# A change to a kernel

A Trainium2 kernel in raw Bass. Each change is traced through the code before it is run; then its result is given, and at the end why.

## The inputs

From the reference program:

~~~python
kernel_name = 'mk_dlrm_tower_d1_rec_r8_6dd591'
~~~

The reference program's inputs, by name, type and shape:

~~~text
dense_ctx: float32 [2048, 16]
ids: int32 [2048, 39]
tbl_0: float32 [1000, 16]
tbl_1: float32 [1000, 16]
tbl_2: float32 [1250, 16]
tbl_3: float32 [125000, 16]
tbl_4: float32 [1250, 16]
tbl_5: float32 [1000, 16]
tbl_6: float32 [1250, 16]
tbl_7: float32 [1000, 16]
tbl_8: float32 [12500, 16]
tbl_9: float32 [1000, 16]
tbl_10: float32 [1000, 16]
tbl_11: float32 [1250, 16]
tbl_12: float32 [12500, 16]
tbl_13: float32 [1250, 16]
tbl_14: float32 [1000, 16]
tbl_15: float32 [12500, 16]
tbl_16: float32 [125000, 16]
tbl_17: float32 [125000, 16]
tbl_18: float32 [12500, 16]
tbl_19: float32 [12500, 16]
tbl_20: float32 [125000, 16]
tbl_21: float32 [125000, 16]
tbl_22: float32 [1000, 16]
tbl_23: float32 [12500, 16]
tbl_24: float32 [12500, 16]
tbl_25: float32 [125000, 16]
tbl_26: float32 [125000, 16]
tbl_27: float32 [12500, 16]
tbl_28: float32 [125000, 16]
tbl_29: float32 [1250, 16]
tbl_30: float32 [12500, 16]
tbl_31: float32 [12500, 16]
tbl_32: float32 [1000, 16]
tbl_33: float32 [1000, 16]
tbl_34: float32 [125000, 16]
tbl_35: float32 [12500, 16]
tbl_36: float32 [125000, 16]
tbl_37: float32 [1250, 16]
tbl_38: float32 [125000, 16]
W_top1: float32 [208, 512]
b_top1: float32 [512]
W_top2: float32 [512, 256]
b_top2: float32 [256]
W_top3: float32 [256, 1]
L0_rec_W0: float32 [1521, 128]
L0_rec_W1: float32 [2496, 128]
~~~

## The kernel

This version passes the check below. Parts that the changes do not touch are left out, as marked.

~~~python
import concourse.bass as bass
from concourse import mybir
from contextlib import ExitStack
P = 128
B = 2048
F = 39
D = 16
L = 128
H = L // 2
TILES = B // P
HALVES = 2
UNITS = TILES * HALVES
DH = D // HALVES
C = DH * P
BANK = 512
SH = 3
ROWS0 = SH * F
PRODUCTS0 = ((0, 0), (1, 0), (0, 1), (1, 1), (0, 2), (1, 2))
STEPS0 = len(PRODUCTS0) + 1
TURNED = (0, 17)
EXTRA = (63, 72)
HALF_A = ((11, 49), (29, 15))
HALF_B = ((29, 10), (1, 39), (8, 15))
HROWS = P // 2
RING = 60
ROWS = 3 * (P // 3)
PAIRS = DH // 2
RING_ROWS = SH * (2 * SH) + ROWS
FQ = 9
STEPS1 = 2 + 2 * FQ
LAYS = 1 + FQ
STEPS = STEPS0 + STEPS1
SPLIT0 = (1, 4)
HALF1 = 12
SPLIT1 = (2, 3, 7, 8, 9, 13, 14)
WHOLE0 = tuple(s for s in range(STEPS0) if s not in SPLIT0)
WHOLE1 = tuple(s for s in range(STEPS1) if s not in SPLIT1)
ORDER0 = SPLIT0 + WHOLE0
AFTER = (0, 1, 3, 5, 7, 9, 11)
NZ = 4
NS = 3
NX = 6
M1, M2 = 512, 256
K1, K2 = M1 // P, M2 // P
CH = B // BANK
CHUNKS = (0, 2, 1, 3)
DENSE = 16
QUAD = P // 4
HOT_GROUPS = (4, 2)
HOT_BITS = (3, 3, 4, 4)
HOT_F = 4
HOT = HOT_F * len(HOT_BITS)
HOT_TILES = len(HOT_GROUPS)
HOT_COL = [sum(HOT_F * D << b for b in HOT_BITS[:q]) for q in range(len(HOT_BITS) + 1)]
FP = mybir.dt.float32
FR = mybir.dt.float32r
U32 = mybir.dt.uint32
ALU = mybir.AluOpType
ACT = mybir.ActivationFunctionType
AX = mybir.AxisListType
def turn_before(u):
    return 13 if u == 0 else 2
def lay_parts(n):
    return sum(2 if k % LAYS == 0 else 4 for k in range(n % NX, n + 1, NX))
def gathers(t):
    return F - (HOT_F * HOT_GROUPS[t] if t < HOT_TILES else 0)
def quad_step(m, k):
    q = 2 * (m - 1) + k
    return 1 + q + (1 + q >= HALF1)
def lay_part(s):
    return divmod(s - (s > HALF1) + 1, 2) if s else (0, 0)
def hot_no(t, q):
    return sum(HOT_GROUPS[:t]) + q
def at0(u, s):
    return s if u == 0 else STEPS0 + STEPS * (u - 1) + AFTER[s] + 1 + s
def at1(u, s):
    return STEPS0 + STEPS * u + s + (sum(a < s for a in AFTER) if u < UNITS - 1 else 0)
WHOLE_AT = sorted([at0(u, s) for u in range(UNITS) for s in WHOLE0] + [at1(u, s) for u in range(UNITS) for s in WHOLE1])
SPLIT_AT = sorted([at0(u, s) for u in range(UNITS) for s in SPLIT0] + [at1(u, s) for u in range(UNITS) for s in SPLIT1])
WHOLE_NO = {place: n for n, place in enumerate(WHOLE_AT)}
HALF_AT = {at0(u, STEPS0 - 1) for u in range(UNITS)} | {at1(u, HALF1) for u in range(UNITS)}
RING_AT = {at0(u, s) for u in range(UNITS) for s in range(STEPS0 - 1)}
SPLIT_NO = {place: n for n, place in enumerate(SPLIT_AT)}
def shape_of(place):
    half = place in HALF_AT
    return ROWS if place in RING_AT else P, BANK if half else C
def tower(nc, ids, tables, hot_ids, hot_tables, hot_consts, ident_in, dense_t, w0_a, w0_b, w1_whole, w1_split, top, top_small, y):
    ctx = ExitStack()
    with ctx:
        def sb(name, shape, dt=FP):
            return ctx.enter_context(nc.sbuf_tensor(name, shape, dt))
        loop = ExitStack()
        def sb_loop(name, shape):
            return loop.enter_context(nc.sbuf_tensor(name, shape, FP))
        def sem(name):
            return ctx.enter_context(nc.semaphore(name))
        x_rows = nc.dram_tensor("x_rows", [UNITS, RING, C], FP, kind="Internal").ap()
# ... lines 98 to 108 left out
        h_pair = sb("h_pair", [P, C])
# ... lines 110 to 128 left out
        h_quad = [[sb_loop(f"h_quad{n}_{k}", [P, C]) for k in range(2)] for n in range(2)]
# ... lines 130 to 139 left out
        hid1_lo = [sb(f"hid1_lo{n}", [P, 2 * C], FR) for n in range(2)]
        def half(t, u):
            return t[:, (u % 2) * C:(u % 2 + 1) * C]
        base = [bases[:, c * C:(c + 1) * C] for c in range(2)]
# ... lines 144 to 156 left out
        def lay(u, m):
            n = (LAYS * u + m) % NX
            return x_lay[:, n * C:(n + 1) * C]
# ... lines 160 to 172 left out
        psA = ctx.enter_context(nc.psum_tensor("psA", [P, 2 * C], FP))
        psB = ctx.enter_context(nc.psum_tensor("psB", [P, 2 * C], FP))
# ... lines 175 to 204 left out
        part_kept = sem("part_kept")
        ring_kept = sem("ring_kept")
        x_kept = sem("x_kept")
        x_stored = sem("x_stored")
        base_loaded = [sem(f"base{n}_loaded") for n in range(2)]
        more_loaded = [sem(f"more{n}_loaded") for n in range(3)]
        half_a_loaded = sem("half_a_loaded")
        half_b_loaded = sem("half_b_loaded")
        lay_loaded = [sem(f"lay_loaded{n}") for n in range(NX)]
        last_loaded = sem("last_loaded")
        h_pair_made = sem("h_pair_made")
        h_half_made = sem("h_half_made")
        h_quad_made = [sem(f"h_quad_made{n}") for n in range(2)]
        z_made = sem("z_made")
        z_used = sem("z_used")
        z_hi_made = sem("z_hi_made")
        z_lo_made = sem("z_lo_made")
        relu0_done = sem("relu0_done")
        relu1_done = sem("relu1_done")
        sum_step = sem("sum_step")
        sum0_done = sem("sum0_done")
        sum1_done = sem("sum1_done")
        top_hi_made = sem("top_hi_made")
        top_lo_made = sem("top_lo_made")
        feat_hi_made = sem("feat_hi_made")
# ... lines 230 to 239 left out
        def hot_out(t, q):
            if t:
                return psB[:, C + q * BANK:C + (q + 1) * BANK]
            ps, first = (psB, HOT_COL[q]) if q < 3 else (psA, 0)
            return ps[:, first:first + HOT_COL[q + 1] - HOT_COL[q]]
        def stored(u, n):
            return x_rows[u, :, :].rearrange("g (q n b) -> n g q b", n=2, b=P)[n]
        def side(n):
            return x_side[n * RING:(n + 1) * RING, :].rearrange("g (q b) -> g q b", b=P)
        block = ctx.enter_context(nc.Block())
        @block.sync
        def _(sp):
            def ring(u, first, rows):
                x = x_rows[u, first:first + rows // SH, :]
                return bass.AP(x.tensor, x.offset, [[C, rows // SH], [C, SH], [1, C]])
            def load_base(u, c):
                if u >= 1:
                    sp.wait_ge(z_made, at0(u - 1, 4 + c) + 1)
                src = x_rows[u, TURNED[c]:TURNED[c] + F, :].unsqueeze(1).to_broadcast([F, SH, C])
                sp.dma_start(base[c][0:ROWS0, :], src).then_inc(base_loaded[c], 16)
                sp.dma_start(base[c][ROWS0:ROWS, :], ring(u, EXTRA[c] // SH, ROWS - ROWS0)).then_inc(base_loaded[c], 16)
            def load_more(u, t):
                if u >= 1:
                    sp.wait_ge(z_made, at0(u - 1, 2 * t + 1) + 1)
                sp.dma_start(more[t][0:ROWS, :], ring(u, SH * t, ROWS)).then_inc(more_loaded[t], 16)
            def load_halves(u):
                if u >= 1:
                    sp.wait_ge(z_made, at0(u - 1, STEPS0 - 1) + 1)
                for dst, loaded, runs in ((half_a, half_a_loaded, HALF_A), (half_b, half_b_loaded, HALF_B)):
                    p = 0
                    for f, rows in runs:
                        src = x_rows[u, f:f + rows, :]
                        for n in range(2):
                            sp.dma_start(dst[n * HROWS + p:n * HROWS + p + rows, :],
                                         src[:, n * BANK:(n + 1) * BANK]).then_inc(loaded, 16)
                        p += rows
            def load_lay(u, m):
                n = LAYS * u + m
                if n >= NX:
                    pu, pm = divmod(n - NX, LAYS)
                    sp.wait_ge(z_made, at1(pu, quad_step(pm, 1) if pm else 0) + 1)
                reps = H if m == 0 else QUAD
                for a in range(P // reps):
                    row = 4 * FQ + a if m == 0 else 4 * (m - 1) + a
                    src = x_rows[u, row:row + 1, :].to_broadcast([reps, C])
                    sp.dma_start(lay(u, m)[a * reps:(a + 1) * reps, :], src).then_inc(lay_loaded[n % NX], 16)
            def load_last(u):
                if u >= 1:
                    sp.wait_ge(z_made, at1(u - 1, HALF1) + 1)
                for n in range(2):
                    src = x_rows[u, F - 1:F, n * BANK:(n + 1) * BANK].to_broadcast([H, BANK])
                    sp.dma_start(x_last[n * H:(n + 1) * H, :], src).then_inc(last_loaded, 16)
            def body(u):
                more_follow = 0 < u < UNITS - 2
                load_lay(u, 6)
                load_lay(u, 7)
                load_lay(u, 8)
                load_lay(u, 9)
                if u + 1 < UNITS:
                    load_lay(u + 1, 0)
                if more_follow:
                    sp.wait_ge(x_stored, 32 * (u + 2) + 32)
                    load_base(u + 2, 0)
                    load_more(u + 2, 0)
                    load_more(u + 2, 1)
                if u + 1 < UNITS:
                    load_lay(u + 1, 1)
                if more_follow:
                    load_base(u + 2, 1)
                    load_more(u + 2, 2)
                if u + 1 < UNITS:
                    load_last(u + 1)
                    load_lay(u + 1, 2)
                if more_follow:
                    load_halves(u + 2)
                if u + 1 < UNITS:
                    for m in range(3, 6):
                        load_lay(u + 1, m)
                if u == 0:
                    sp.wait_ge(x_stored, 32 * 2 + 32)
                    load_base(2, 0)
                    load_more(2, 0)
                    load_base(2, 1)
                    load_more(2, 1)
                    load_more(2, 2)
                    load_halves(2)
            sp.dma_start(ids_all[:, 0:1, :], ids[:, 0:1, :].bitcast(U32)).then_inc(ids_loaded, 16)
            sp.dma_start(hot_row[0], hot_ids[0].bitcast(U32)).then_inc(hot_ids_loaded[0], 16)
            sp.dma_start(hot_const[:, :], hot_consts).then_inc(hot_const_loaded, 16)
            sp.dma_start(hot_row[1], hot_ids[1].bitcast(U32)).then_inc(hot_ids_loaded[1], 16)
            sp.dma_start(ids_all[:, 1:TILES, :], ids[:, 1:TILES, :].bitcast(U32)).then_inc(ids_rest_loaded, 16)
            sp.dma_start(ident[:, :], ident_in).then_inc(ident_loaded, 16)
            sp.wait_ge(hot_tab_loaded[1], 16)
            sp.dma_start(w0_raw_a, w0_a).then_inc(w0_loaded, 16)
            sp.dma_start(w0_raw_b, w0_b).then_inc(w0_loaded, 16)
            sp.dma_start(w1_raw, w1_split).then_inc(w1_raw_loaded, 16)
            sp.dma_start(w1[:, :, :], w1_whole).then_inc(w1_loaded, 16)
            sp.dma_start(small[:, :], top_small).then_inc(small_loaded, 16)
            sp.dma_start(feat_d[0:H, 0:B // 2], dense_t[0]).then_inc(dense_loaded, 16)
            sp.dma_start(feat_d[H:P, B // 2:B], dense_t[1]).then_inc(dense_loaded, 16)
            def store_x(u):
                sp.wait_ge(x_kept, u + 1)
                for n in range(2):
                    sp.dma_start(stored(u, n), side(n)).then_inc(x_stored, 16)
            store_x(0)
            sp.wait_ge(x_stored, 32)
            sp.wait_ge(hot_found, hot_no(HOT_TILES, 0))
            load_lay(0, 0)
            load_last(0)
            load_lay(0, 1)
            load_lay(0, 2)
            store_x(1)
            sp.wait_ge(x_stored, 64)
            load_base(1, 0)
            load_more(1, 0)
            load_base(1, 1)
            load_more(1, 1)
            load_lay(0, 3)
            load_more(1, 2)
            load_halves(1)
            load_lay(0, 4)
            load_lay(0, 5)
            for u in range(UNITS):
                body(u)
                if u == UNITS - 2:
                    sp.wait_ge(z_made, at0(UNITS - 1, STEPS0 - 1) + 1)
                    sp.dma_start(bases[:, :], top[:, 0:2 * C]).then_inc(top_loaded, 16)
                    sp.dma_start(w_top[1], top[:, 2 * C:]).then_inc(top_loaded, 16)
            sp.wait_ge(y_kept, CH)
            y_tiles = y.rearrange("(q n b) o -> n o q b", n=2, b=P)
            for n in range(2):
                part = y_row[n].rearrange("o (q b) -> o q b", b=P)
                sp.dma_start(y_tiles[n], part).then_inc(y_stored, 16)
            sp.wait_ge(y_stored, 32)
        @block.gpsimd
        def _(pool):
            pool.wait_ge(ids_loaded, 16)
            for t in range(TILES):
                if t >= 2:
                    pool.wait_ge(spread, 2 * t - 2)
                if t == 1:
                    pool.wait_ge(ids_rest_loaded, 16)
                for f in range(F - gathers(t), F):
                    nc.gpsimd.indirect_dma_start(emb[t % 2][:, f * D:(f + 1) * D], None, tables[f],
                                                 bass.IndirectOffsetOnAxis(ids_all[:, t, f:f + 1], 0)).then_inc(gathered[t % 2], 16)
        @block.tensor
        def _(pe):
            def turn_x(u):
                pe.wait_ge(spread, u + 1)
                if u >= 2:
                    pe.wait_ge(relu0_done, u - 1)
                for q in range(PAIRS):
                    pair = emb_spread[:, 2 * q:2 * q + 2, :].rearrange("p d g -> p (d g)")
                    last = nc.tensor.transpose(half(psA, u)[0:2 * RING, q * P:(q + 1) * P], pair, ident[:, :])
                last.then_inc(x_turned, 1)
            def product(ps, place, k, w, first, last):
                pe.wait_ge(z_made, place + 1)
                for c in range(C // BANK):
                    cs = slice(c * BANK, (c + 1) * BANK)
                    mm = nc.tensor.matmul(ps[:, cs], w[0:k, :], z[WHOLE_NO[place] % NZ][0:k, cs], start=first, stop=last)
                mm.then_inc(z_used, 1)
            def half_product(ps, place, w, last):
                pe.wait_ge(z_made, place + 1)
                for n in range(2):
                    rows = slice(n * HROWS, (n + 1) * HROWS)
                    mm = nc.tensor.matmul(ps[:, n * BANK:(n + 1) * BANK], w[rows, :],
                                          z[WHOLE_NO[place] % NZ][rows, 0:BANK], start=False, stop=last)
                mm.then_inc(z_used, 1)
            def split_product(ps, place, k, w_hi, w_lo, first, last):
                n = SPLIT_NO[place]
# ... lines 410 to 417 left out
                for c in range(C // BANK):
                    cs = slice(c * BANK, (c + 1) * BANK)
                    mm = nc.tensor.matmul(ps[:, cs], w_hi[0:k, :], z_lo[n % NS][0:k, cs], start=False, stop=last)
                mm.then_inc(z_used, 1)
            def step0(u, s):
                if s == 0:
                    pe.wait_ge(x_kept, u + 1)
                if s == STEPS0 - 1:
                    half_product(half(psA, u), at0(u, s), w0[:, ORDER0.index(s), :], True)
                elif s in SPLIT0:
                    n = SPLIT0.index(s)
                    split_product(half(psA, u), at0(u, s), ROWS, w0_hi[:, n, :], w0_lo[:, n, :], s == 0, False)
                else:
                    product(half(psA, u), at0(u, s), ROWS, w0[:, ORDER0.index(s), :], s == 0, False)
            def step1(u, s):
                if s == 0 and u >= 2:
                    pe.wait_ge(relu1_done, u - 1)
                if s == HALF1:
                    half_product(half(psB, u), at1(u, s), w1[:, WHOLE1.index(s), :], False)
                elif s in SPLIT1:
                    n = SPLIT1.index(s)
                    split_product(half(psB, u), at1(u, s), P, w1_hi[:, n, :], w1_lo[:, n, :], s == 0, s == STEPS1 - 1)
                else:
                    product(half(psB, u), at1(u, s), P, w1[:, WHOLE1.index(s), :], s == 0, s == STEPS1 - 1)
            def spread_hot(t, q):
                pe.wait_ge(hot_cast, t + 1)
                if t:
                    pe.wait_ge(hot_read, 3)
                rows = slice(QUAD * q, QUAD * q + HOT_F)
                nc.tensor.matmul((psB if t else psA)[:, q * BANK:(q + 1) * BANK], hot_ones[rows, :], hot_highf[t][rows, :],
                                 start=True, stop=True).then_inc(hot_spread, 1)
            def find_hot(t, q):
                pe.wait_ge(hot_made, hot_no(t, min(q + 1, HOT_GROUPS[t])))
                if t == 0:
                    pe.wait_ge(hot_tab_loaded[q], 16)
                width = D << HOT_BITS[q]
                for n in range(HOT_F):
                    f = HOT_F * q + n
                    mm = nc.tensor.matmul(hot_out(t, q)[:, n * width:(n + 1) * width], hot[t][:, f * P:(f + 1) * P],
                                          hot_tab[:, HOT_COL[q] + n * width:HOT_COL[q] + (n + 1) * width], start=True, stop=True)
                mm.then_inc(hot_found, 1)
# ... lines 459 to 465 left out
            def turn_part(n):
# ... lines 467 to 475 left out
                if n in (3, 5, 6):
                    pe.wait_ge(part_kept, (1, 2, 3)[(3, 5, 6).index(n)])
                if n == 4:
                    pe.wait_ge(ring_kept, 1)
                rows = ROWS if n < 5 else HROWS
                for d in range(DH):
                    last = nc.tensor.transpose(home[0:rows, d * P:(d + 1) * P], src[:, d, :], ident[:, :])
                last.then_inc(part_turned, 1)
            turn_x(0)
# ... lines 485 to 487 left out
            pe.wait_ge(w0_lo_made, 1)
            step0(0, 0)
            turn_part(6)
            for s in range(1, 4):
                step0(0, s)
            pe.wait_ge(part_kept, 6)
            turn_x(1)
            for s in range(4, STEPS0):
                step0(0, s)
            pe.wait_ge(w1_loaded, 16)
            pe.wait_ge(w1_lo_made, 1)
            for u in range(UNITS):
                for s in range(STEPS1):
                    if s == turn_before(u) and u + 2 < UNITS:
                        turn_x(u + 2)
                    step1(u, s)
                    if s in AFTER and u + 1 < UNITS:
                        step0(u + 1, AFTER.index(s))
            def three(ps, w_hi, w_lo, hi, lo, first, last):
                nc.tensor.matmul(ps, w_hi, hi, start=first, stop=False)
                nc.tensor.matmul(ps, w_lo, hi, start=False, stop=False)
                return nc.tensor.matmul(ps, w_hi, lo, start=False, stop=last)
            def top1(i):
                c = CHUNKS[i]
                pe.wait_ge(feat_hi_made, i + 1)
                pe.wait_ge(feat_lo_made, i + 1)
                for m in range(K1):
                    if i:
                        pe.wait_ge(top1_kept, (i - 1) * K1 + m + 1)
                    ms = slice(m * P, (m + 1) * P)
                    for k, (w_hi, w_lo) in enumerate((wt1c, wt1d[2 * c // CH])):
                        cs = slice(k * BANK, (k + 1) * BANK)
                        mm = three(psA[:, m * BANK:(m + 1) * BANK], w_hi[:, ms], w_lo[:, ms],
                                   feat_hi[i % 2][:, cs], feat_lo[i % 2][:, cs], k == 0, k == 1)
                    mm.then_inc(top1_done, 1)
            pe.wait_ge(top_hi_made, 2)
# ... lines 524 to 526 left out
            for i in range(CH):
                if i + 1 < CH:
                    top1(i + 1)
                for k in range(2):
                    pe.wait_ge(hid1_hi_made, 2 * i + k + 1)
                    pe.wait_ge(hid1_lo_made, 2 * i + k + 1)
                    for m in range(K2):
                        if i and k == 0:
                            pe.wait_ge(top2_kept, (i - 1) * K2 + m + 1)
                        for n in range(2):
                            ws = slice((2 * k + n) * M2 + m * P, (2 * k + n) * M2 + (m + 1) * P)
                            cs = slice((2 * k + n) * BANK, (2 * k + n + 1) * BANK)
                            mm = three(psB[:, m * BANK:(m + 1) * BANK], wt2[0][:, ws], wt2[1][:, ws],
                                       hid1_hi[i % 2][:, cs], hid1_lo[i % 2][:, cs], k + n == 0, k + n == 2)
                        if k:
                            mm.then_inc(top2_done, 1)
                if i == 0:
                    pe.wait_ge(relu1_done, UNITS)
                else:
                    pe.wait_ge(y_kept, i)
                for k in range(K2):
# ... lines 548 to 552 left out
        def _(act):
            def spread_x(u):
                t = u // 2
                if t < HOT_TILES:
                    act.wait_ge(hot_kept, hot_no(t + 1, 0))
                act.wait_ge(gathered[t % 2], 16 * sum(gathers(n) for n in range(t % 2, t + 1, 2)))
                if u >= 1:
                    act.wait_ge(x_turned, u)
                for g, count in ((0, F), (F, RING - F)):
                    src = emb[t % 2][:, 0:count * D].rearrange("p (g d) -> p d g", d=D)[:, DH * (u % 2):DH * (u % 2) + DH, :]
                    op = nc.scalar.activation(emb_spread[:, :, g:g + count], src, ACT.Copy)
                op.then_inc(spread, 1)
            def keep_x(u):
                act.wait_ge(x_turned, u + 1)
                if u >= 1:
                    act.wait_ge(x_stored, 32 * u)
                nc.scalar.activation(x_side[:, :], half(psA, u)[0:2 * RING, 0:BANK], ACT.Copy).then_inc(x_kept, 1)
                if u >= 2:
                    act.wait_ge(x_kept, u + 1)
                    for n in range(2):
                        act.dma_start(stored(u, n), side(n)).then_inc(x_stored, 16)
            def relu0(u):
                act.wait_ge(z_used, at0(u, STEPS0 - 1) + 1)
                h = half(psA, u)
                if u >= 1:
                    act.wait_ge(z_made, at1(u - 1, 0) + 1)
                for n in range(2):
                    op = nc.scalar.activation(h_pair[n * H:(n + 1) * H, :], h[0:H, :], ACT.Relu)
                op.then_inc(h_pair_made, 1)
                if u >= 2:
                    act.wait_ge(z_made, at1(u - 2, STEPS1 - 1) + 1)
                for k in range(2):
                    for n in range(4):
                        op = nc.scalar.activation(h_quad[u % 2][k][n * QUAD:(n + 1) * QUAD, :],
                                                  h[k * QUAD:(k + 1) * QUAD, :], ACT.Relu)
                    op.then_inc(h_quad_made[k], 1)
                if u >= 1:
                    act.wait_ge(z_made, at1(u - 1, HALF1) + 1)
                for n in range(2):
                    op = nc.scalar.activation(h_half[n * H:(n + 1) * H, :], h[0:H, n * BANK:(n + 1) * BANK], ACT.Relu)
                op.then_inc(h_half_made, 1)
                if u >= 4:
                    act.wait_ge(sum0_done, u // 4 * 2)
                rows = slice(0, H) if u % 4 >= 2 else slice(H, P)
                nc.scalar.activation(half(r0, u)[rows, :], h[H:P, :], ACT.Relu).then_inc(relu0_done, 1)
            def relu1(u):
                act.wait_ge(z_used, at1(u, STEPS1 - 1) + 1)
                if u >= 2:
                    act.wait_ge(sum1_done, u // 2)
                nc.scalar.activation(half(r1, u), half(psB, u), ACT.Relu).then_inc(relu1_done, 1)
            def high(place):
                k, cols = shape_of(place)
                n = SPLIT_NO[place]
                act.wait_ge(z_made, place + 1)
                if n >= NS:
                    act.wait_ge(z_used, SPLIT_AT[n - NS] + 1)
                nc.scalar.activation(z_hi[n % NS][0:k, 0:cols], z_split[n % NS][0:k, 0:cols], ACT.Copy).then_inc(z_hi_made, 1)
            def body(u):
                for s in range(STEPS1):
                    if s == turn_before(u) - 2 and u + 2 < UNITS:
                        spread_x(u + 2)
                    if s == turn_before(u) + 2 and u + 2 < UNITS:
                        keep_x(u + 2)
                    if s in SPLIT1:
                        high(at1(u, s))
                    if s in AFTER and AFTER.index(s) in SPLIT0 and u + 1 < UNITS:
                        high(at0(u + 1, AFTER.index(s)))
                    if s == 6 and u >= 1:
                        relu1(u - 1)
                    if s == 7 and u == UNITS - 1:
                        act.wait_ge(top_loaded, 32)
                        nc.scalar.activation(w_top_hi[:, 0:2 * C], w_top[0], ACT.Copy).then_inc(top_hi_made, 1)
                        nc.scalar.activation(w_top_hi[:, 2 * C:], w_top[1], ACT.Copy).then_inc(top_hi_made, 1)
                if u + 1 < UNITS:
                    relu0(u + 1)
            act.wait_ge(hot_ids_loaded[0], 16)
            for q in range(len(HOT_BITS)):
                cols = slice(HOT_COL[q], HOT_COL[q + 1])
                act.dma_start(hot_tab[:, cols], hot_tables[:, cols]).then_inc(hot_tab_loaded[q], 16)
            act.wait_ge(w0_made, 1)
            nc.scalar.activation(w0_hi[:, :, :], w0[:, 0:len(SPLIT0), :], ACT.Copy).then_inc(w0_hi_made, 1)
            act.wait_ge(w1_raw_loaded, 16)
            nc.scalar.activation(w1_hi[:, :, :], w1_raw, ACT.Copy).then_inc(w1_hi_made, 1)
            def keep_part(n, dst, home):
                act.wait_ge(part_turned, n + 1)
                nc.scalar.activation(dst, home[0:ROWS, :], ACT.Copy).then_inc(part_kept, 1)
            def keep_half(n, dst, home):
                act.wait_ge(part_turned, n + 1)
                for c in range(2):
                    op = nc.scalar.activation(dst[c * HROWS:(c + 1) * HROWS, :], home[0:HROWS, c * BANK:(c + 1) * BANK], ACT.Copy)
                op.then_inc(part_kept, 1)
            spread_x(0)
            keep_x(0)
            keep_part(0, base[0][0:ROWS, :], half(psA, 1))
            keep_part(2, base[1][0:ROWS, :], half(psB, 1))
            keep_part(3, more[1][0:ROWS, :], half(psA, 1))
            high(at0(0, SPLIT0[0]))
            keep_part(4, more[2][0:ROWS, :], half(psB, 0))
            keep_half(5, half_a, half(psB, 1))
# ... lines 652 to 660 left out
            def feat_high(i):
# ... lines 662 to 672 left out
                nc.scalar.activation(feat_hi[i % 2][:, 0:BANK], feat_c[:, cs], ACT.Copy)
                nc.scalar.activation(feat_hi[i % 2][:, BANK:], feat_d[:, cs], ACT.Copy).then_inc(feat_hi_made, 1)
            def top1_keep(i):
                for m in range(K1):
# ... lines 677 to 709 left out
        def _(dve):
            def make(place, a, b):
                k, cols = shape_of(place)
                if place in SPLIT_NO:
                    n = SPLIT_NO[place]
                    if n >= NS:
                        dve.wait_ge(z_lo_made, n - NS + 1)
                    out = z_split[n % NS]
                else:
                    n = WHOLE_NO[place]
                    if n >= NZ:
                        dve.wait_ge(z_used, WHOLE_AT[n - NZ] + 1)
                    out = z[n % NZ]
                nc.vector.tensor_tensor(out[0:k, 0:cols], a[0:k, 0:cols], b[0:k, 0:cols], ALU.mult).then_inc(z_made, 1)
            def low(place):
                k, cols = shape_of(place)
                n = SPLIT_NO[place]
                dve.wait_ge(z_hi_made, n + 1)
                if n >= NS:
                    dve.wait_ge(z_used, SPLIT_AT[n - NS] + 1)
                nc.vector.tensor_tensor(z_lo[n % NS][0:k, 0:cols], z_split[n % NS][0:k, 0:cols], z_hi[n % NS][0:k, 0:cols].bitcast(FP),
                                        ALU.subtract).then_inc(z_lo_made, 1)
            def step0(u, s):
                if s == STEPS0 - 1:
                    if u == 0:
                        dve.wait_ge(part_kept, 6)
                    else:
                        dve.wait_ge(half_a_loaded, 32 * len(HALF_A) * u)
                        dve.wait_ge(half_b_loaded, 32 * len(HALF_B) * u)
                    make(at0(u, s), half_a, half_b)
                    return
                c, t = PRODUCTS0[s]
                if u == 0:
                    if c == 0 or t == 0:
                        dve.wait_ge(part_kept, c + t + 1 + (t > 0))
                else:
                    if t == 0:
                        dve.wait_ge(base_loaded[c], 32 * u)
                    if c == 0:
                        dve.wait_ge(more_loaded[t], 16 * u)
                make(at0(u, s), base[c], more[t])
            def step1(u, s):
                if s == HALF1:
                    dve.wait_ge(last_loaded, 32 * u + 32)
                    dve.wait_ge(h_half_made, u + 1)
                    make(at1(u, s), h_half, x_last)
                    return
                m, k = lay_part(s)
                n = LAYS * u + m
                if k == 0:
                    dve.wait_ge(lay_loaded[n % NX], 16 * lay_parts(n))
                if s == 0:
                    dve.wait_ge(h_pair_made, u + 1)
                elif m == 1:
                    dve.wait_ge(h_quad_made[k], u + 1)
                make(at1(u, s), h_quad[u % 2][k] if s else h_pair, lay(u, m))
            def low_before(place):
                if place - 1 in SPLIT_NO:
                    low(place - 1)
            def sum_over_d(r, n):
                width = C
                for step in range(3):
                    nc.vector.tensor_tensor(r[:, 0:width], r[:, 0:width], r[:, width:2 * width], ALU.add).then_inc(sum_step, 1)
                    dve.wait_ge(sum_step, 3 * n + step + 1)
                    width //= 2
            def add_last(r, rows, feat, t, done):
                col = t % 2 * (B // 2) + t // 2 * P
                nc.vector.tensor_tensor(feat[rows, col:col + P], r[rows, 0:P], r[rows, P:2 * P], ALU.add).then_inc(done, 1)
            def sum0(q):
                dve.wait_ge(relu0_done, 4 * q + 4)
                sum_over_d(r0, 3 * q + 1)
                add_last(r0, slice(H, P), feat_d, 2 * q, sum0_done)
                add_last(r0, slice(0, H), feat_d, 2 * q + 1, sum0_done)
            def sum1(t):
                dve.wait_ge(relu1_done, 2 * t + 2)
                sum_over_d(r1, t + (t + 1) // 2)
                add_last(r1, slice(0, P), feat_c, t, sum1_done)
            def split_top():
                dve.wait_ge(top_loaded, 32)
                dve.wait_ge(top_hi_made, 2)
                for t, cs in zip(w_top, (slice(0, 2 * C), slice(2 * C, 2 * C + M1))):
                    nc.vector.tensor_tensor(w_top_lo[:, cs], t, w_top_hi[:, cs].bitcast(FP), ALU.subtract).then_inc(top_lo_made, 1)
            def body(u):
                for s in range(STEPS1):
                    step1(u, s)
                    if s == 15 and u == UNITS - 1:
                        split_top()
                    low_before(at1(u, s))
                    if s in AFTER and u + 1 < UNITS:
                        step0(u + 1, AFTER.index(s))
                        low_before(at0(u + 1, AFTER.index(s)))
                    if s == STEPS1 - 2 and u % 2 == 0 and u >= 2:
                        sum1(u // 2 - 1)
                    if s == STEPS1 - 2 and u % 4 == 3:
                        sum0(u // 4)
            def cut_hot(t):
                dve.wait_ge(hot_ids_loaded[t], 16)
                if t:
                    dve.wait_ge(ids_rest_loaded, 16)
                else:
                    dve.wait_ge(ids_loaded, 16)
                for n in range(HOT_GROUPS[t] // 2):
                    b = HOT_BITS[2 * n]
                    rows = slice(n * H, (n + 1) * H)
                    nc.vector.tensor_scalar(hot_high[t][rows, :], hot_row[t][rows, :], b, None, ALU.logical_shift_right)
                    fs = slice(n * HOT // 2, (n + 1) * HOT // 2)
                    op = nc.vector.tensor_scalar(hot_low[:, t, fs], ids_all[:, t, fs], (1 << b) - 1, None, ALU.bitwise_and)
                op.then_inc(hot_cut, 1)
                dve.wait_ge(hot_cut, t + 1)
                rows = slice(0, H * HOT_GROUPS[t] // 2)
                nc.vector.tensor_copy(hot_highf[t][rows, :], hot_high[t][rows, :]).then_inc(hot_cast, 1)
                fs = slice(0, HOT_F * HOT_GROUPS[t])
                nc.vector.tensor_copy(hot_lowf[:, t, fs], hot_low[:, t, fs]).then_inc(hot_masked, 1)
            def mask_hot(t):
                dve.wait_ge(hot_const_loaded, 16)
                dve.wait_ge(hot_masked, 2 * t + 1)
                for n in range(HOT_GROUPS[t] // 2):
                    m = 1 << HOT_BITS[2 * n]
                    low_bits = hot_lowf[:, t, n * HOT // 2:(n + 1) * HOT // 2].unsqueeze(2).to_broadcast([P, HOT // 2, m])
                    each = hot_iota[:, 0:m].unsqueeze(1).to_broadcast([P, HOT // 2, m])
                    op = nc.vector.tensor_tensor(hot_mask[n][:, t, :, :], low_bits, each, ALU.is_equal)
                op.then_inc(hot_masked, 1)
            def make_hot(t, q):
                dve.wait_ge(hot_spread, hot_no(t, q + 1))
                cols = slice(q * BANK, (q + 1) * BANK)
                nc.vector.tensor_scalar(hot[t][:, cols], (psB if t else psA)[:, cols], hot_index, None, ALU.is_equal).then_inc(hot_made, 1)
            def pick_hot(t, q):
                dve.wait_ge(hot_found, hot_no(t, q + 1))
                dve.wait_ge(hot_masked, 2 * t + 2)
                if hot_no(t, q) >= 2:
                    dve.wait_ge(hot_kept, hot_no(t, q) - 1)
                m = 1 << HOT_BITS[q]
                part = hot_part[q % 2][:, 0:HOT_F * m * D].rearrange("p (f d m) -> p f d m", f=HOT_F, m=m)
                found = hot_out(t, q).rearrange("p (f d m) -> p f d m", f=HOT_F, m=m)
                chosen = hot_mask[q // 2][:, t, q % 2 * HOT_F:(q % 2 + 1) * HOT_F, :].unsqueeze(2).to_broadcast([P, HOT_F, D, m])
                nc.vector.tensor_tensor(part, found, chosen, ALU.mult).then_inc(hot_read, 1)
            def keep_hot(t, q):
                dve.wait_ge(hot_read, hot_no(t, q + 1))
                m = 1 << HOT_BITS[q]
                part = hot_part[q % 2][:, 0:HOT_F * m * D].rearrange("p (f d m) -> p f d m", f=HOT_F, m=m)
                rows = emb[t][:, q * HOT_F * D:(q + 1) * HOT_F * D].rearrange("p (f d) -> p f d", f=HOT_F)
                nc.vector.tensor_reduce(rows, part, AX.X, ALU.add).then_inc(hot_kept, 1)
            def choose_hot(t):
                pick_hot(t, 0)
                for q in range(1, HOT_GROUPS[t]):
                    pick_hot(t, q)
                    keep_hot(t, q - 1)
                keep_hot(t, HOT_GROUPS[t] - 1)
# ... lines 858 to 864 left out
            dve.wait_ge(w0_loaded, 32)
            nc.vector.tensor_tensor(w0[:, :, :], w0_raw_a, w0_raw_b, ALU.add).then_inc(w0_made, 1)
            dve.wait_ge(w0_hi_made, 1)
            nc.vector.tensor_tensor(w0_lo[:, :, :], w0[:, 0:len(SPLIT0), :], w0_hi[:, :, :].bitcast(FP),
# ... lines 869 to 876 left out
            def ring_of(first, groups):
                x = emb_spread[:, :, first:first + groups]
                return bass.AP(x.tensor, x.offset, [list(x.ap[0]), [RING, DH], [1, groups], [1, SH]])
            def in_groups(x):
                return x.rearrange("p d (g n) -> p d g n", n=SH)
            def spread_base(c):
                if c == 0:
                    dve.wait_ge(spread, 1)
                x = emb_spread[:, :, TURNED[c]:TURNED[c] + F].unsqueeze(3).to_broadcast([P, DH, F, SH])
                nc.vector.tensor_copy(in_groups(base_spread[c][:, :, 0:ROWS0]), x)
                nc.vector.tensor_copy(in_groups(base_spread[c][:, :, ROWS0:ROWS]),
                                      ring_of(EXTRA[c] // SH, (ROWS - ROWS0) // SH)).then_inc(part_spread, 1)
            def spread_half(c, runs):
                p = 0
                for f, rows in runs:
                    op = nc.vector.tensor_copy(half_spread[c][:, :, p:p + rows], emb_spread[:, :, f:f + rows])
                    p += rows
                op.then_inc(part_spread, 1)
            spread_base(0)
            nc.vector.tensor_copy(in_groups(ring_spread), ring_of(0, RING_ROWS // SH)).then_inc(part_spread, 1)
            spread_base(1)
            spread_half(0, HALF_A)
            spread_half(1, HALF_B)
            dve.wait_ge(part_turned, 2)
            nc.vector.tensor_copy(more[0][0:ROWS, :], half(psB, 0)[0:ROWS, :]).then_inc(ring_kept, 1)
            dve.wait_ge(ring_kept, 1)
            for s in range(STEPS0):
                step0(0, s)
                low_before(at0(0, s))
            for u in range(UNITS):
                body(u)
            def feat_low(i):
                c = CHUNKS[i]
                cs = slice(c * BANK, (c + 1) * BANK)
                dve.wait_ge(feat_hi_made, i + 1)
                if i >= 2:
                    dve.wait_ge(top1_done, (i - 1) * K1)
                hi, lo = feat_hi[i % 2][:, :].bitcast(FP), feat_lo[i % 2]
                nc.vector.tensor_tensor(lo[:, 0:BANK], feat_c[:, cs], hi[:, 0:BANK], ALU.subtract)
                nc.vector.tensor_tensor(lo[:, BANK:], feat_d[:, cs], hi[:, BANK:], ALU.subtract).then_inc(feat_lo_made, 1)
            def hid1_low(i):
                for k in range(2):
                    dve.wait_ge(hid1_hi_made, 2 * i + k + 1)
                    if i >= 2:
                        dve.wait_ge(top2_done, (i - 1) * K2)
                    cs = slice(k * C, (k + 1) * C)
                    nc.vector.tensor_tensor(hid1_lo[i % 2][:, cs], hid1[i % 2][:, cs], hid1_hi[i % 2][:, cs].bitcast(FP),
                                            ALU.subtract).then_inc(hid1_lo_made, 1)
            feat_low(0)
# ... lines 926 to 932 left out
def kernel(**inputs):
# ... lines 934 to 938 left out
    def given(name, value=None):
        a = np.ascontiguousarray(inputs[name] if value is None else value)
        arrays[f"in_{name}"] = a
        return nc.dram_tensor(f"in_{name}", a.shape, mybir.dt.from_np(a.dtype), kind="ExternalInput").ap()
# ... lines 943 to 965 left out
    def ring(r):
        return (r // SH + r % SH) % F
    def rows(s):
        if s == STEPS0 - 1:
            one = [(f + n) % F for f, k in HALF_A for n in range(k)]
            two = [(f + n) % F for f, k in HALF_B for n in range(k)]
            return one, two
        c, t = PRODUCTS0[s]
        one = [(p // SH + TURNED[c]) % F if p < ROWS0 else ring(EXTRA[c] + p - ROWS0) for p in range(ROWS)]
        two = [ring(3 * SH * t + p) for p in range(ROWS)]
        return one, two
# ... lines 977 to 980 left out
        for p, (one, two) in enumerate(zip(*rows(s))):
# ... lines 982 to 1009 left out
    y = nc.dram_tensor("out_y", (B, 1), FP, kind="ExternalOutput").ap()
# ... lines 1011 to 1017 left out
~~~

## The check

Each version is built for the chip and then run in the instruction-level simulator with its race detector on. The run must end, and the outputs must be finite and agree with the reference within bounds. A version can fail by a data race, a semaphore race, a deadlock, NaN or inf, wrong values, a read of memory that it has not written, or a refusal by the build. The simulator fills memory that was never written with NaN and refuses most reads of bytes that still belong to an earlier tile. The race detector takes semaphore waits and drains, with what follows from them, as order. Queue order serves between TensorE's matmuls and transposes, except in the row-tile case below; on another engine it does not order a compute instruction's write after an earlier compute instruction's read, whatever the distance. It also counts as data races, when nothing orders them, two engines on one PSUM bank and 32-partition quadrant, reads included; two matmuls from different row tiles of one tiling mode into one bank and quadrant; and two Pool instructions in which different Q7 cores both read or both write the same 16 partitions, the cores being counted from each operand's start partition. A wait on an engine's compute instruction covers its earlier compute instructions. Most reads of SBUF or PSUM bytes last written under another tensor's name are refused, padding included.

## Change 1, to the kernel above

~~~diff
--- before.py
+++ after.py
@@ -37,6 +37,7 @@
 WHOLE1 = tuple(s for s in range(STEPS1) if s not in SPLIT1)
 ORDER0 = SPLIT0 + WHOLE0
 AFTER = (0, 1, 3, 5, 7, 9, 11)
+FIRST_AFTER = (1, 3, 4, 5, 7, 9, 11)
 NZ = 4
 NS = 3
 NX = 6
@@ -58,8 +59,10 @@
 ALU = mybir.AluOpType
 ACT = mybir.ActivationFunctionType
 AX = mybir.AxisListType
+def after(u):
+    return (FIRST_AFTER if u == 0 else AFTER) if u < UNITS - 1 else ()
 def turn_before(u):
-    return 13 if u == 0 else 2
+    return 9 if u == 0 else 2
 def lay_parts(n):
     return sum(2 if k % LAYS == 0 else 4 for k in range(n % NX, n + 1, NX))
 def gathers(t):
@@ -72,9 +75,9 @@
 def hot_no(t, q):
     return sum(HOT_GROUPS[:t]) + q
 def at0(u, s):
-    return s if u == 0 else STEPS0 + STEPS * (u - 1) + AFTER[s] + 1 + s
+    return s if u == 0 else STEPS0 + STEPS * (u - 1) + after(u - 1)[s] + 1 + s
 def at1(u, s):
-    return STEPS0 + STEPS * u + s + (sum(a < s for a in AFTER) if u < UNITS - 1 else 0)
+    return STEPS0 + STEPS * u + s + sum(a < s for a in after(u))
 WHOLE_AT = sorted([at0(u, s) for u in range(UNITS) for s in WHOLE0] + [at1(u, s) for u in range(UNITS) for s in WHOLE1])
 SPLIT_AT = sorted([at0(u, s) for u in range(UNITS) for s in SPLIT0] + [at1(u, s) for u in range(UNITS) for s in SPLIT1])
 WHOLE_NO = {place: n for n, place in enumerate(WHOLE_AT)}
@@ -214,6 +217,8 @@
         last_loaded = sem("last_loaded")
         h_pair_made = sem("h_pair_made")
         h_half_made = sem("h_half_made")
+        pair_copied = sem("pair_copied")
+        quad_copied = sem("quad_copied")
         h_quad_made = [sem(f"h_quad_made{n}") for n in range(2)]
         z_made = sem("z_made")
         z_used = sem("z_used")
@@ -290,19 +295,22 @@
                     src = x_rows[u, F - 1:F, n * BANK:(n + 1) * BANK].to_broadcast([H, BANK])
                     sp.dma_start(x_last[n * H:(n + 1) * H, :], src).then_inc(last_loaded, 16)
             def body(u):
-                more_follow = 0 < u < UNITS - 2
+                more_follow = u < UNITS - 2
                 load_lay(u, 6)
                 load_lay(u, 7)
                 load_lay(u, 8)
                 load_lay(u, 9)
                 if u + 1 < UNITS:
                     load_lay(u + 1, 0)
+                if u == 0:
+                    store_x(2)
+                    load_lay(1, 1)
                 if more_follow:
                     sp.wait_ge(x_stored, 32 * (u + 2) + 32)
                     load_base(u + 2, 0)
                     load_more(u + 2, 0)
                     load_more(u + 2, 1)
-                if u + 1 < UNITS:
+                if 0 < u < UNITS - 1:
                     load_lay(u + 1, 1)
                 if more_follow:
                     load_base(u + 2, 1)
@@ -315,14 +323,6 @@
                 if u + 1 < UNITS:
                     for m in range(3, 6):
                         load_lay(u + 1, m)
-                if u == 0:
-                    sp.wait_ge(x_stored, 32 * 2 + 32)
-                    load_base(2, 0)
-                    load_more(2, 0)
-                    load_base(2, 1)
-                    load_more(2, 1)
-                    load_more(2, 2)
-                    load_halves(2)
             sp.dma_start(ids_all[:, 0:1, :], ids[:, 0:1, :].bitcast(U32)).then_inc(ids_loaded, 16)
             sp.dma_start(hot_row[0], hot_ids[0].bitcast(U32)).then_inc(hot_ids_loaded[0], 16)
             sp.dma_start(hot_const[:, :], hot_consts).then_inc(hot_const_loaded, 16)
@@ -348,17 +348,17 @@
             load_last(0)
             load_lay(0, 1)
             load_lay(0, 2)
+            load_lay(0, 3)
+            load_lay(0, 4)
             store_x(1)
             sp.wait_ge(x_stored, 64)
             load_base(1, 0)
             load_more(1, 0)
             load_base(1, 1)
             load_more(1, 1)
-            load_lay(0, 3)
+            load_lay(0, 5)
             load_more(1, 2)
             load_halves(1)
-            load_lay(0, 4)
-            load_lay(0, 5)
             for u in range(UNITS):
                 body(u)
                 if u == UNITS - 2:
@@ -501,8 +501,8 @@
                     if s == turn_before(u) and u + 2 < UNITS:
                         turn_x(u + 2)
                     step1(u, s)
-                    if s in AFTER and u + 1 < UNITS:
-                        step0(u + 1, AFTER.index(s))
+                    if s in after(u):
+                        step0(u + 1, after(u).index(s))
             def three(ps, w_hi, w_lo, hi, lo, first, last):
                 nc.tensor.matmul(ps, w_hi, hi, start=first, stop=False)
                 nc.tensor.matmul(ps, w_lo, hi, start=False, stop=False)
@@ -567,15 +567,17 @@
                 if u >= 1:
                     act.wait_ge(x_stored, 32 * u)
                 nc.scalar.activation(x_side[:, :], half(psA, u)[0:2 * RING, 0:BANK], ACT.Copy).then_inc(x_kept, 1)
-                if u >= 2:
+                if u >= 3:
                     act.wait_ge(x_kept, u + 1)
                     for n in range(2):
                         act.dma_start(stored(u, n), side(n)).then_inc(x_stored, 16)
             def relu0(u):
                 act.wait_ge(z_used, at0(u, STEPS0 - 1) + 1)
                 h = half(psA, u)
-                if u >= 1:
-                    act.wait_ge(z_made, at1(u - 1, 0) + 1)
+                if u == 0:
+                    relu0_first(h)
+                    return
+                act.wait_ge(z_made, at1(u - 1, 0) + 1)
                 for n in range(2):
                     op = nc.scalar.activation(h_pair[n * H:(n + 1) * H, :], h[0:H, :], ACT.Relu)
                 op.then_inc(h_pair_made, 1)
@@ -586,6 +588,23 @@
                         op = nc.scalar.activation(h_quad[u % 2][k][n * QUAD:(n + 1) * QUAD, :],
                                                   h[k * QUAD:(k + 1) * QUAD, :], ACT.Relu)
                     op.then_inc(h_quad_made[k], 1)
+                relu0_rest(u)
+            def relu0_first(h):
+                one, two = slice(0, BANK), slice(BANK, C)
+                for n in range(2):
+                    op = nc.scalar.activation(h_pair[n * H:(n + 1) * H, one], h[0:H, one], ACT.Relu)
+                op.then_inc(h_pair_made, 1)
+                for n in range(4):
+                    op = nc.scalar.activation(h_quad[0][0][n * QUAD:(n + 1) * QUAD, one], h[0:QUAD, one], ACT.Relu)
+                op.then_inc(h_quad_made[0], 1)
+                for cs in (one, two):
+                    if cs == two:
+                        act.wait_ge(quad_copied, 4)
+                    for n in range(4):
+                        op = nc.scalar.activation(h_quad[0][1][n * QUAD:(n + 1) * QUAD, cs], h[QUAD:2 * QUAD, cs], ACT.Relu)
+                op.then_inc(h_quad_made[1], 1)
+            def relu0_rest(u):
+                h = half(psA, u)
                 if u >= 1:
                     act.wait_ge(z_made, at1(u - 1, HALF1) + 1)
                 for n in range(2):
@@ -615,8 +634,10 @@
                         keep_x(u + 2)
                     if s in SPLIT1:
                         high(at1(u, s))
-                    if s in AFTER and AFTER.index(s) in SPLIT0 and u + 1 < UNITS:
-                        high(at0(u + 1, AFTER.index(s)))
+                    if s in after(u) and after(u).index(s) in SPLIT0:
+                        high(at0(u + 1, after(u).index(s)))
+                    if s == after(0)[1] and u == 0:
+                        relu0_rest(0)
                     if s == 6 and u >= 1:
                         relu1(u - 1)
                     if s == 7 and u == UNITS - 1:
@@ -760,7 +781,13 @@
                     dve.wait_ge(lay_loaded[n % NX], 16 * lay_parts(n))
                 if s == 0:
                     dve.wait_ge(h_pair_made, u + 1)
+                    if u == 0:
+                        dve.wait_ge(pair_copied, 2)
                 elif m == 1:
+                    if u == 0 and k == 0:
+                        for j in range(4):
+                            relu_copy(h_quad[0][0][j * QUAD:(j + 1) * QUAD, BANK:C], slice(0, QUAD), quad_copied)
+                        dve.wait_ge(quad_copied, 4)
                     dve.wait_ge(h_quad_made[k], u + 1)
                 make(at1(u, s), h_quad[u % 2][k] if s else h_pair, lay(u, m))
             def low_before(place):
@@ -795,9 +822,9 @@
                     if s == 15 and u == UNITS - 1:
                         split_top()
                     low_before(at1(u, s))
-                    if s in AFTER and u + 1 < UNITS:
-                        step0(u + 1, AFTER.index(s))
-                        low_before(at0(u + 1, AFTER.index(s)))
+                    if s in after(u):
+                        step0(u + 1, after(u).index(s))
+                        low_before(at0(u + 1, after(u).index(s)))
                     if s == STEPS1 - 2 and u % 2 == 0 and u >= 2:
                         sum1(u // 2 - 1)
                     if s == STEPS1 - 2 and u % 4 == 3:
@@ -903,6 +930,11 @@
             for s in range(STEPS0):
                 step0(0, s)
                 low_before(at0(0, s))
+            def relu_copy(out, rows, made):
+                nc.vector.tensor_scalar(out, psA[rows, BANK:C], 0.0, None, ALU.max).then_inc(made, 1)
+            dve.wait_ge(z_used, at0(0, STEPS0 - 1) + 1)
+            for n in range(2):
+                relu_copy(h_pair[n * H:(n + 1) * H, BANK:C], slice(0, H), pair_copied)
             for u in range(UNITS):
                 body(u)
             def feat_low(i):
~~~

### Trace

1. The hunks in order.
- `FIRST_AFTER`, `after(u)`, `at0`, `at1`: the interleaving of unit 1's first-layer steps into unit 0 moves, with some of the place numbers.
- `turn_before(0)` goes from 13 to 9: `turn_x(2)`, `spread_x(2)` and `keep_x(2)` move.
- New semaphores `pair_copied` and `quad_copied`.
- SP `body`: `more_follow` includes u=0, SP issues `store_x(2)`, `load_lay(1, 1)` moves, and the tail block for u=0 goes.
- SP prologue: `load_lay(0, 3)`, `(0, 4)` and `(0, 5)` move earlier.
- PE and DVE loops use `after(u)`; ACT loop likewise, plus `relu0_rest(0)` at s=3.
- ACT `keep_x`: own store from u=3.
- ACT `relu0(0)` is split; DVE takes columns 512:1024 of `h_pair` and `h_quad[0][0]`, reading psA bank 1.

2. Do place numbers stay a permutation? For u=0, `at1(0,0)`=7 and `at1(0,1)`=8; `at0(1,0)`=7+1+1+0=9. Then s=2 gives 10, s=3 gives 11, `at0(1,1)`=12, s=4 gives 13, `at0(1,2)`=14, s=5 gives 15, `at0(1,3)`=16, s=6 17, s=7 18, `at0(1,4)`=19, s=8 20, s=9 21, `at0(1,5)`=22, s=10 23, s=11 24, `at0(1,6)`=25, s=12 26, s=19 33. For u=1, `at1(1,0)`=7+27=34. In a middle unit `after(u)` is `AFTER`, as before. At u=31 it is empty and `at1` has no addend; `at0(31,s)` uses `after(30)`. PE and DVE walk the same order, so `z_made` and `z_used` still match places.

3. Can the split ring (NS=3) lock? Split places are 1, 4, 10, 11, 12, 18, 19, 20, 21, and so on. ACT's order at s=3 is `high(11)`, `high(12)`; at s=7, `high(18)`, `high(19)`; so it is ascending. DVE makes 21 (n=8), which needs `z_lo_made` 6, the low of place 18, done right after making 19. `low(21)` needs `z_used` 19, and PE can consume 18 once its low exists. The high of 21 needs the same. No cycle. Whole steps wait for a place at least four back, whose lows are already issued.

4. PSUM in the split relu. `half(psA, 0)` is columns 0:1024, banks 0 and 1. DVE starts with `dve.wait_ge(z_used, at0(0, STEPS0 - 1) + 1)`, value 7, so PE's `half_product` is finished. DVE reads bank 1, partitions 0:64. ACT reads `h[0:H, one]` and `h[0:QUAD, one]`, bank 0, then `h[QUAD:2 * QUAD, one]`, still bank 0. Before bank 1 it has `act.wait_ge(quad_copied, 4)`. DVE's four quad copies read quadrant 0 of bank 1 and follow the pair copies; the wait covers those too. PE meanwhile writes psB and psA banks 2 and 3. No shared bank and quadrant is unordered.

5. Does that wait deadlock? DVE at s=0 needs `h_pair_made` 1 and `pair_copied` 2; ACT gave the first before it waits. At s=1, `lay_part(1)`=(1,0), and the four `relu_copy` calls need only `lay_loaded[1]`. Then `h_quad_made[0]` 1 was also incremented before ACT's wait. At s=2 DVE waits on `h_quad_made[1]`, raised after both column halves. Everything is closed by ACT's order of increments.

6. Are the halves complete at the reads? `make(7)` reads all of `h_pair`: lower columns by `h_pair_made`, upper by `dve.wait_ge(pair_copied, 2)`. `make(8)` reads `h_quad[0][0]`: 4 copies waited, ACT's part waited. The writes are disjoint in columns. Later overwrites: `relu0(1)` waits `z_made` 8 for `h_pair`; `relu0(2)` waits `z_made` for `at1(0,19)`. Both cover the DVE writes as earlier DVE instructions.

7. Operand legality. `tensor_scalar(out, psA[rows, BANK:C], 0.0, None, ALU.max)` has one fp32 PSUM input of 512 columns, inside one bank, and an SBUF output. Starts are 0/64 for 64 partitions and 0/32/64/96 for 32, as ACT's forms use. VectorE may read PSUM. The value is relu. `relu_copy` is defined before `body` runs, and `step1` is not called earlier.

8. `relu0_rest(0)` runs at ACT s=3, reading banks 0 and 1, quadrants 0 to 3, after ACT's `quad_copied` wait. It fills `h_half` (needed at place 26) and r0, then raises `relu0_done` to 1. Before it ACT needs `z_made` 13 only. `turn_x(2)` now stands before s=9 and waits `relu0_done` 1 and `spread` 3. So the bank 0 overwrite follows ACT's reads, and later bank 1 writes follow DVE's reads through ACT's wait.

9. `spread_x(2)` at s=7: it needs `hot_kept` 6, gathers of tile 1, and `x_turned` 2. Pool has no `spread` wait at t=1, and the other items stand in the prologue (partly left out). `keep_x(2)` at s=11 needs `x_turned` 3 and `x_stored` 64. PE gets there after place 20, whose highs ACT issued at s=8. No circle.

10. Store of unit 2. SP: `store_x(2)` waits `x_kept` 3, issues two DMAs, then waits `x_stored` 32*2+32=96. Could ACT's unit 3 store fill that count? `keep_x(3)` waits `x_stored` 96 before it writes `x_side`, and its DMAs come later; so 96 is met by units 0 to 2 only. The same wait protects `x_side`.

11. Does SP, held in `store_x(2)`, starve anyone? Before it SP has issued lays (0,6) to (0,9), with z_made waits 8, 11, 14, 18, and (1,0) with 21. All of unit 0's lays, `x_last` and unit 1's base, more and half loads precede. DVE can thus finish unit 0 without SP. `load_lay(1, 1)` waits 24.

12. The dropped u=0 tail had the 96 wait and seven loads; all return through `more_follow`. Waits: base 0 at 20, more 0 at 13, more 1 at 17, base 1 and more 2 at 23, halves at 26. Each is after that buffer's last read: `PRODUCTS0[4]`=(0,2) for base 0, `[5]` for base 1. Lay (1,1) is loaded exactly once, by `0 < u < UNITS - 1` for the rest. Body(1) loads `x_rows[2]` after the 96 wait.

13. Prologue: slots 3 and 4 are now written before `store_x(1)`, losing the x_kept 2 and z_made 5 and 6 waits; slot 5 loses z_made 7. Source rows of unit 0 are safe by `sp.wait_ge(x_stored, 32)`. Do those slots hold early scratch such as `w0_raw_a`, `w1_raw` or the spread parts? These views are declared in left-out lines, so nothing printed shows a clash; the printed guard is only `hot_found` 6. This stays unproved. Counts: slot 3 gets 4 parts, 64, as `lay_parts(3)` wants.

14. Weighing. Numbering, rings, store ownership and both relu halves close. The riskiest new access is the DVE reading psA bank 1 beside ACT, closed by `act.wait_ge(quad_copied, 4)`. The remaining doubt is possible aliasing of lay slots 3 to 5, which would be a race. The forecast is a pass.

Verdict before the run: it passes the check (chance of passing: 77 in 100).

### Result

The version passed the check. It also gave the right result on a Trainium2 chip.

## Why change 1 passed

A near version failed with a data race:

~~~text
PsumBankConflict: PSUM bank conflict (core 0): Activation READ(psA) and the earlier DVE READ(psA) both use PSUM bank 0, partitions 0-31, and nothing orders them: the earlier instruction is DVE instruction #57 and engine Activation is only synchronized with DVE instructions through #54.
Prior Instruction I-11020 : DVE TensorScalarPtr out=[dt.float32@h_quad0_0_set+98304:[[1024, 32], [1, 1024]]] in=[dt.float32@psA_set:[[2048, 32], [1, 1024]], 0] op0=AluOpType.max reverse0=False op1=AluOpType.bypass reverse1=False apply_transpose=False is_tensor_scalar_addr=False is_scalar_tensor_tensor=False is_tensor_tensor_scan=False negate_second_output=False  update:S[quad_copied]++1
[cut]
~~~

From that version to this one (the hunks that bear on the fault; one other is left out):

~~~diff
--- before.py
+++ after.py
@@ -575,7 +575,9 @@
                 act.wait_ge(z_used, at0(u, STEPS0 - 1) + 1)
                 h = half(psA, u)
-                if u >= 1:
-                    act.wait_ge(z_made, at1(u - 1, 0) + 1)
-                for n in range(2 if u else 1):
+                if u == 0:
+                    relu0_first(h)
+                    return
+                act.wait_ge(z_made, at1(u - 1, 0) + 1)
+                for n in range(2):
                     op = nc.scalar.activation(h_pair[n * H:(n + 1) * H, :], h[0:H, :], ACT.Relu)
                 op.then_inc(h_pair_made, 1)
@@ -583,10 +585,23 @@
                     act.wait_ge(z_made, at1(u - 2, STEPS1 - 1) + 1)
                 for k in range(2):
-                    for n in range(4 if u or k else 2):
+                    for n in range(4):
                         op = nc.scalar.activation(h_quad[u % 2][k][n * QUAD:(n + 1) * QUAD, :],
                                                   h[k * QUAD:(k + 1) * QUAD, :], ACT.Relu)
                     op.then_inc(h_quad_made[k], 1)
-                if u:
-                    relu0_rest(u)
+                relu0_rest(u)
+            def relu0_first(h):
+                one, two = slice(0, BANK), slice(BANK, C)
+                for n in range(2):
+                    op = nc.scalar.activation(h_pair[n * H:(n + 1) * H, one], h[0:H, one], ACT.Relu)
+                op.then_inc(h_pair_made, 1)
+                for n in range(4):
+                    op = nc.scalar.activation(h_quad[0][0][n * QUAD:(n + 1) * QUAD, one], h[0:QUAD, one], ACT.Relu)
+                op.then_inc(h_quad_made[0], 1)
+                for cs in (one, two):
+                    if cs == two:
+                        act.wait_ge(quad_copied, 4)
+                    for n in range(4):
+                        op = nc.scalar.activation(h_quad[0][1][n * QUAD:(n + 1) * QUAD, cs], h[QUAD:2 * QUAD, cs], ACT.Relu)
+                op.then_inc(h_quad_made[1], 1)
             def relu0_rest(u):
                 h = half(psA, u)
@@ -767,8 +782,12 @@
                 if s == 0:
                     dve.wait_ge(h_pair_made, u + 1)
+                    if u == 0:
+                        dve.wait_ge(pair_copied, 2)
                 elif m == 1:
+                    if u == 0 and k == 0:
+                        for j in range(4):
+                            relu_copy(h_quad[0][0][j * QUAD:(j + 1) * QUAD, BANK:C], slice(0, QUAD), quad_copied)
+                        dve.wait_ge(quad_copied, 4)
                     dve.wait_ge(h_quad_made[k], u + 1)
-                    if u == 0 and k == 0:
-                        dve.wait_ge(quad_copied, 2)
                 make(at1(u, s), h_quad[u % 2][k] if s else h_pair, lay(u, m))
             def low_before(place):
@@ -913,10 +932,8 @@
                 low_before(at0(0, s))
             def relu_copy(out, rows, made):
-                nc.vector.tensor_scalar(out, half(psA, 0)[rows, :], 0.0, None, ALU.max).then_inc(made, 1)
+                nc.vector.tensor_scalar(out, psA[rows, BANK:C], 0.0, None, ALU.max).then_inc(made, 1)
             dve.wait_ge(z_used, at0(0, STEPS0 - 1) + 1)
-            relu_copy(h_pair[H:P, :], slice(0, H), pair_copied)
-            for n in range(2, 4):
-                relu_copy(h_quad[0][0][n * QUAD:(n + 1) * QUAD, :], slice(0, QUAD), quad_copied)
-            dve.wait_ge(pair_copied, 1)
+            for n in range(2):
+                relu_copy(h_pair[n * H:(n + 1) * H, BANK:C], slice(0, H), pair_copied)
             for u in range(UNITS):
                 body(u)
~~~

The easiest place to break is the first relu of unit 0, where DVE and Activation both read finished sums out of psA. The rule comes from the PSUM page and the message: two engines may not touch one bank and 32-partition quadrant unordered, two reads included.

The near version's DVE read `half(psA, 0)[rows, :]`, 1024 columns and so banks 0 and 1, while `relu0` read the same banks. The message names a DVE max of 32 partitions by 1024 columns into h_quad0_0 at offset 98304, which is partition 96: the n=3 quad copy, DVE #57. Activation was ordered with DVE only through #54. Its own instruction is cut; likely it is one of the `relu0` reads.

Here DVE reads only `psA[rows, BANK:C]`, bank 1. In `relu0_first`, Activation reads only bank 0 (`one`) until `act.wait_ge(quad_copied, 4)`. The fourth increment belongs to the last quad copy, and a wait on it covers the earlier pair copies. Only then does Activation read bank 1, and `relu0_rest(0)` follows at s=3. The circle stays open because Activation raises `h_pair_made`, which DVE awaits ahead of its quad copies, before that wait; DVE awaits `h_quad_made[0]` only after those copies. The chip run also gave the right result.

The trace in hindsight. The forecast was right. Step 4 decided it, with step 5 for deadlock.

Step 12, "seven loads": the removed tail has six load calls.

Step 8, "ACT needs z_made 13 only": `high(11)` and `high(12)` also wait `z_used` 2 and 5, already met by the 7 in `relu0(0)`.

Step 13, "the printed guard is only `hot_found` 6": `x_kept` 1, `x_stored` 32 and `hot_tab_loaded[1]` also precede. Its list of lost waits is short too: slot 4 loses z_made 7 as well, and both slots lose `x_stored` 64.

Step 13's aliasing doubt rested on left-out declarations; the pass settles it for the simulator. Steps 4 and 8 assume where `relu0(0)` is called, which is left out, as step 9 does for the prologue.

To carry over. When a PSUM evacuation is shared between ScalarE and VectorE, list the bank and quadrant of every read on both engines, and find the semaphore wait that precedes each crossing into the other's bank; reads against reads count.
